# A change to a kernel

A Trainium2 kernel in raw Bass. Each change is traced through the code before it is run; then its result is given, and at the end why.

## The inputs

The reference program's inputs, by name, type and shape:

~~~text
x: float32 [8, 1024, 128]
adj: int32 [1024, 1024]
L0_gnn_Wq: float32 [128, 128]
L0_gnn_bq: float32 [128]
L0_gnn_Wk: float32 [128, 128]
L0_gnn_bk: float32 [128]
L0_gnn_Wv: float32 [128, 128]
L0_gnn_bv: float32 [128]
L0_gnn_Wo: float32 [128, 128]
L0_gnn_bo: float32 [128]
L0_gnn_gamma: float32 [128]
L0_gnn_beta: float32 [128]
L1_gnn_W: float32 [4, 128, 32]
L1_gnn_a: float32 [4, 64]
L2_gnn_W: float32 [8, 128, 16]
L2_gnn_a_src: float32 [8, 16]
L2_gnn_a_dst: float32 [8, 16]
L2_gnn_beta_tilde: float32 []
L2_gnn_W_out: float32 [128, 128]
L3_gnn_W1: float32 [128, 128]
L3_gnn_W2: float32 [128, 128]
L3_gnn_W3: float32 [128, 128]
~~~

## The kernel

This version passes the check below. Parts that the changes do not touch are left out, as marked.

~~~python
from contextlib import ExitStack
import concourse.bass as bass
from concourse import mybir
F32 = mybir.dt.float32
F32R = mybir.dt.float32r
BF16 = mybir.dt.bfloat16
I32 = mybir.dt.int32
F8 = mybir.dt.float8e4
ALU = mybir.AluOpType
ACT = mybir.ActivationFunctionType
AX = mybir.AxisListType
RMAX = bass.bass_isa.ReduceOp.max
# ... lines 13 to 15 left out
T = N // P
# ... lines 17 to 24 left out
class Core:
    def __init__(self, nc, ctx):
# ... lines 27 to 31 left out
        self.h_t = sb("h_t", [P, N], F32)
# ... lines 33 to 53 left out
class Norm:
# ... lines 55 to 93 left out
    def act_h_t(self, eng, n):
        eng.wait_ge(self.h_turned, self.upto(n))
        eng.activation(self.c.h_t[:, :], self.aux[:, :], ACT.Copy).then_inc(self.h_t_ready, 1)
# ... lines 97 to 119 left out
def project_nodes(eng, out, h_t, w):
    for t in range(T):
        ins = eng.matmul(out[:, t, :], h_t[:, t * P:(t + 1) * P], w, start=True, stop=True)
    return ins
def project_rows(eng, out, w, h_t):
    for i in range(2):
        ins = eng.matmul(out[:, i * HALF:(i + 1) * HALF], w, h_t[:, i * HALF:(i + 1) * HALF],
                         start=True, stop=True)
    return ins
def layer0(c, x_in, adj_t, w):
    nc = c.nc
    H, DH = 4, F // 4
# ... lines 132 to 135 left out
    with ExitStack() as ctx:
# ... lines 137 to 157 left out
        u = c.h_t[:, 0:HALF].rearrange("p (t f) -> p t f", t=4)
# ... lines 159 to 186 left out
        def _(sp):
# ... lines 188 to 216 left out
            def stage(b, par, first, more):
                if more:
# ... lines 219 to 221 left out
        def _(pool):
# ... lines 223 to 255 left out
            def stage(b, par, first, more):
                for i in range(STEPS):
                    if not (first and i < 9):
                        add(b, i)
                    if more:
                        if i == 1:
                            nm.pool_rstd(pool, b + 1)
                        elif i == 8:
# ... lines 264 to 276 left out
        def _(pe):
# ... lines 278 to 281 left out
            def turn(n, par):
# ... lines 283 to 285 left out
            def q(n):
                pe.wait_ge(nm.h_t_ready, nm.upto(n))
                project_rows(pe, aux, wq[:, :], c.h_t).then_inc(q_projected, 1)
            def k(n):
                pe.wait_ge(q_split, n + 1)
                project_rows(pe, aux, wk[:, :], c.h_t).then_inc(k_projected, 1)
            def vv(n):
                pe.wait_ge(k_split, n + 1)
                project_nodes(pe, aux_t, c.h_t, wv[:, :]).then_inc(v_projected, 1)
            def prepare(n, par):
                turn(n, par)
# ... lines 297 to 319 left out
            def values(b, par, i):
# ... lines 321 to 337 left out
            def stage(b, par, first, more):
# ... lines 339 to 344 left out
                for i in range(STEPS):
# ... lines 346 to 350 left out
                    if not (first and i == 0):
                        sums(before[0], before[2])
                        values(*before)
                    if more or i + 1 < STEPS:
# ... lines 355 to 360 left out
                    if more:
                        if i == 4:
                            turn(n, 1 - par)
                        elif i == 6:
                            q(n)
                        elif i == 8:
                            k(n)
                        elif i == 12:
                            vv(n)
                    if i == 14:
                        if more:
# ... lines 372 to 374 left out
            def tail():
# ... lines 376 to 378 left out
                values(B - 1, 1, STEPS - 1)
# ... lines 380 to 390 left out
        def _(act):
# ... lines 392 to 395 left out
            def h_t(n):
# ... lines 397 to 408 left out
            def prepare(n, par):
                nm.act_h(act, n, par)
                h_t(n)
# ... lines 412 to 419 left out
            def exps(b, i, hp):
# ... lines 421 to 429 left out
            def stage(b, par, first, more):
                n = b + 1
                for i in range(STEPS):
                    if i >= 2:
                        copy_chunk(b, i - 2)
                    elif not first:
                        copy_chunk(b - 1, i + STEPS - 2)
                    exps(b, i, 0)
                    exps(b, i, 1)
                    if more:
# ... lines 440 to 444 left out
                        elif i == 5:
                            h_t(n)
                        elif i == 7:
                            q(n)
                        elif i == 11:
# ... lines 450 to 456 left out
        def _(dve):
# ... lines 458 to 532 left out
            def weigh(b, i):
# ... lines 534 to 536 left out
                values = chunk[:, j, :]
                dve.tensor_tensor(ctx_sb[:, half, :] if j == 0 else values, values, ctx_ps[:, :],
# ... lines 539 to 571 left out
            def stage(b, par, first, more):
# ... lines 573 to 575 left out
                elif isinstance(b, int) and b == 1:
                    dve.wait_ge(x_loaded[2], 16 * (B - 2))
                for i in range(STEPS):
# ... lines 579 to 583 left out
                    elif i == 0 and not first:
                        invert(b - 1, 1)
                    clip(b, i, 1)
                    if not first:
                        if i == 2:
                            residual(b - 1, 1 - par, 0)
                        elif i == 4:
                            update(b - 1, 0)
                        elif i == 14:
                            residual(b - 1, 1 - par, 1)
                        elif i == 15:
                            update(b - 1, 1)
                    if more:
                        if i == 0:
                            nm.dve_stats(dve, n)
                        elif i == 1:
                            nm.dve_moments(dve, n)
                        elif i == 7:
                            low(n, q_hi, bq, q_split)
                        elif i == 11:
                            low(n, k_hi, bk, k_split)
                        elif i == 13:
                            v_out(n, 1 - par)
            def tail():
                for i in range(9):
# ... lines 609 to 611 left out
                    elif i == 4:
# ... lines 613 to 617 left out
def additive_layer(c, layer, w):
    nc = c.nc
    H = HEADS[layer]
# ... lines 621 to 630 left out
    with ExitStack() as ctx:
# ... lines 632 to 694 left out
            flat = parts[par][:, :, :, :, :, :].rearrange("p t h q k c -> p (t h q k c)").bitcast(BF16)
            return flat.rearrange("p (n two) -> p n two", two=2)[:, :, 1].rearrange(
                "p (t h q c) -> p t h q c", t=T, h=H, q=3)
        def pieces(slot, b, par, first, more, far, soon, later, opening):
            if first:
                for step, n in opening.get(slot, ()):
                    step(n, n % 2)
                return
            if more:
                for step in soon.get(slot, ()):
                    step(b + 1, 1 - par)
            if far:
                for step in later.get(slot, ()):
                    step(b + 2, par)
        @block.sync
        def _(sp):
            sp.dma_start(wv[:, :], w["wv"]).then_inc(loaded, 16)
            if layer == 2:
                sp.dma_start(w_out[:, :], w["w_out_t"]).then_inc(loaded, 16)
            if layer == 1:
                for t in range(T):
                    sp.dma_start(adj_in[t], w["adj_t"][t * P:(t + 1) * P, :]).then_inc(adj_loaded, 16)
            sp.sem_inc(row_stored, 16)
            def store_rows(n, par):
                sp.wait_ge(row_ready, n + 2)
                sp.dma_start(s_dram[par], s_row[:, :]).then_inc(row_stored, 16)
            def stage(b, par, first, more, far):
                sp.wait_ge(row_stored, 16 * b + 32)
                for h in range(H):
                    if more and H == 8 and h == H - 1:
                        store_rows(b + 1, 1 - par)
                    wait_apart(c, sp, steep_ready, SC * (H * b + h + 1))
                    sp.wait_ge(own_ready, OWN * (H * b + h + 1))
                    sp.dma_start(s_all[:, h % 2, :], s_dram[par, h, :].partition_broadcast(P)).then_inc(s_loaded[h % 2], 16)
                if more and H == 4:
                    store_rows(b + 1, 1 - par)
            walk_ahead(sp, lambda: store_rows(0, 0), stage)
        @block.gpsimd
        def _(pool):
            def rstd(n):
                if not (isinstance(n, int) and n == 0):
                    pool.wait_ge(nm.h_ready, nm.upto(n) - 1)
                nm.pool_rstd(pool, n)
            def top_all(n):
                wait_apart(c, pool, top_partial, n + 1)
                pool.partition_all_reduce(top[:, :], top_part[:, :], P, RMAX).then_inc(top_ready, 1)
            def prepare():
                rstd(0)
                top_all(0)
                rstd(1)
            def stage(b, par, first, more, far):
                if first:
                    top_all(1)
                if far:
                    rstd(b + 2)
                    top_all(b + 2)
            walk_ahead(pool, prepare, stage)
        @block.tensor
        def _(pe):
            pe.sem_inc(acc_summed, RING * READS)
            pe.wait_ge(loaded, 16 * layer)
            def turn(n, par):
                pe.wait_ge(row_ready, n + 1)
                nm.pe_turn(pe, n, par)
            def values(n, par):
                pe.wait_ge(nm.h_t_ready, nm.upto(n))
                project_nodes(pe, aux_t, c.h_t, wv[:, :]).then_inc(v_projected, 1)
            def columns(n, par):
                pe.wait_ge(wh_ready, n + 1)
                for t in range(T):
                    ins = pe.matmul(aux[:, t * 2 * H:(t + 1) * 2 * H], c.h_t[:, t * P:(t + 1) * P],
                                    wa[:, :, :].rearrange("p k h -> p (k h)"), start=True, stop=True)
                ins.then_inc(sd_projected, 1)
            def rows(n, par):
                pe.wait_ge(sd_ready, n + 1)
                for i in range(2):
                    ins = pe.matmul(aux[0:H, i * HALF:(i + 1) * HALF], wa[:, 0, :],
                                    c.h_t[:, i * HALF:(i + 1) * HALF], start=True, stop=True)
                ins.then_inc(row_projected, 1)
            def prepare():
# ... lines 775 to 783 stand in the diff
                           9: [(turn, 2)], 11: [(values, 2)], 13: [(columns, 2)], 15: [(rows, 2)]}
            def bases(b, par):
                for it in range(T):
                    if it >= 2:
                        wait_apart(c, pe, base_ready, T * b + it - 1)
                    for jt in range(T):
                        ins = pe.matmul(post[:, it % 2, 0:H * 3 * W1].rearrange("p (h k c) -> p h k c", h=H, k=3),
                                        c.edge[:, jt, it * P:(it + 1) * P], halves(par)[:, jt, :, :, W1:2 * W1],
                                        start=(jt == 0), stop=(jt == T - 1))
                    ins.then_inc(base_summed, 1)
            def head(b, par, h, its):
                x = H * b + h
                if its[0] == 0:
                    wait_apart(c, pe, g_ready, 2 * x + 2)
                for it in its:
                    k = it // PER
                    if it % PER == 0:
                        wait_apart(c, pe, acc_read, READS * x + k + 1)
                    bank, o = (READS * h + k) % 4, (it % PER) * NS
                    for jt in range(T):
                        ins = pe.matmul(acc[:, bank, o:o + NS], g[:, h % RING, jt, it * P:(it + 1) * P],
                                        halves(par)[:, jt, h, :, :].rearrange("p q c -> p (q c)"),
                                        start=(jt == 0), stop=(jt == T - 1))
                    if it % PER == PER - 1:
                        ins.then_inc(acc_summed, 1)
            def out_turn(b):
                pe.wait_ge(out_ready, b + 1)
                for t in range(T):
                    ins = pe.transpose(post_t[:, t, :], out[:, t, :], c.ident[:, :])
                ins.then_inc(out_turned, 1)
            def out_project(b):
                pe.wait_ge(out_t_ready, b + 1)
                project_nodes(pe, post_t, out_t, w_out[:, :]).then_inc(out_projected, 1)
            def stage(b, par, first, more, far):
                for h in range(H):
                    if h == 0:
                        wait_apart(c, pe, parts_ready, b + 1)
                    head(b, par, h, range(MID))
                    pieces(2 * h + 1, b, par, first, more, far, {}, later, opening)
                    head(b, par, h, range(MID, T))
                    if h == 2:
                        bases(b, par)
                    pieces(2 * h + 2, b, par, first, more, far, {}, later, opening)
                    if layer == 2 and not first:
                        if h == 3:
                            pe.wait_ge(base_ready, T * b + T)
                            out_turn(b - 1)
                        elif h == 4:
                            out_project(b - 1)
            def tail():
                if layer == 2:
                    out_turn(B - 1)
                    out_project(B - 1)
            walk_ahead(pe, prepare, stage, tail)
        @block.scalar
        def _(act):
            act.sem_inc(row_ready, 1)
            act.sem_inc(steep_ready, 2 * SC)
            def copy(out_ap, in_ap, done):
                act.activation(out_ap, in_ap, ACT.Copy).then_inc(done, 1)
            def h(n, par):
                nm.act_h(act, n, par)
            def h_t(n, par):
                nm.act_h_t(act, n)
            def wh_out(n, par):
                act.wait_ge(v_projected, n + 1)
                if not (isinstance(n, int) and n == 0):
                    act.wait_ge(vals_ready, n)
                copy(wh[:, :, :, :].rearrange("p t h d -> p (t h d)"), aux[:, :], wh_ready)
            def row_out(n, par):
                act.wait_ge(row_projected, n + 1)
                act.wait_ge(row_stored, 16 * n + 16)
                copy(s_row[:, :], aux[0:H, :], row_ready)
            def exps(n, par):
                act.wait_ge(z_parts, n + 1)
                prior = {"bias": c.prior[:, 0:1]} if layer == 2 else {}
                act.activation(keyf[:, :, :, 0], dz[:, :, :], ACT.Exp, **prior)
                act.activation(keyf[:, :, :, 1], dz[:, :, :], ACT.Exp, scale=0.2, **prior).then_inc(factors, 1)
            def ratios(n, par):
                if not (isinstance(n, int) and n < 2):
                    act.wait_ge(downs, n - 1)
                act.activation(ratio[par][:, :, :], z_ratio[:, :, :], ACT.Exp).then_inc(ratio_ready, 1)
            def prepare():
                for step in (h, h_t, wh_out, row_out, exps, ratios):
                    step(0, 0)
                h(1, 1)
# ... lines 870 to 877 stand in the diff
                opening = {2: [(h_t, 1)], 4: [(wh_out, 1)], 8: [(row_out, 1)], 10: [(exps, 1), (h, 2)],
                           11: [(ratios, 1)], 14: [(h_t, 2)]}
            def compare(b, par, h, jt):
                if h == 0 and jt == 0:
                    wait_apart(c, act, d_ready, b + 1)
                act.activation(g[:, h % RING, jt, :], s_all[:, h % 2, :], ACT.Relu,
                               bias=steep_d[par][:, jt, h:h + 1], scale=STEEP, saturate=False).then_inc(steep_ready, 1)
            def neg_exp(b):
                act.wait_ge(neg_ready, b + 1)
                act.activation(neg[:, :, :], neg[:, :, :], ACT.Exp).then_inc(exp_ready, 1)
            def out_t_copy(b):
                act.wait_ge(out_turned, b + 1)
                copy(out_t[:, :], post[:, :, :].rearrange("p a n -> p (a n)"), out_t_ready)
            def stage(b, par, first, more, far):
                for h in range(H):
                    act.wait_ge(s_loaded[h % 2], 16 * (H // 2) * b + 16 * (h // 2) + 16)
                    wait_apart(c, act, acc_summed, READS * (H * b + h + 1))
                    for jt in range(SC):
                        compare(b, par, h, jt)
                        if jt == SC // 2 - 1:
                            pieces(2 * h + 1, b, par, first, more, far, soon, later, opening)
                    pieces(2 * h + 2, b, par, first, more, far, soon, later, opening)
                    if not first:
                        if layer == 1 and h == 3:
                            neg_exp(b - 1)
                        elif layer == 2 and h == 4:
                            out_t_copy(b - 1)
            walk_ahead(act, prepare, stage, lambda: neg_exp(B - 1) if layer == 1 else out_t_copy(B - 1))
        @block.vector
        def _(dve):
            dve.sem_inc(own_ready, 2 * OWN)
            dve.sem_inc(acc_read, (4 // READS) * READS)
            def stats(n, par):
                nm.dve_stats(dve, n)
                if not (isinstance(n, int) and n == 0):
                    dve.wait_ge(nm.offset_done, nm.upto(n) - 1)
                nm.dve_moments(dve, n)
            def sd_out(n, par):
                dve.wait_ge(sd_projected, n + 1)
                dve.tensor_copy(sd[:, :, :, :].rearrange("p t k h -> p (t k h)"), aux[:, 0:T * 2 * H]).then_inc(sd_ready, 1)
                dve.wait_ge(sd_ready, n + 1)
                dve.tensor_reduce(top_part[:, :], sd[:, :, 1, :].rearrange("p t h -> p h t"), AX.X,
                                  ALU.max).then_inc(top_partial, 1)
                dve.tensor_scalar(steep_d[par][:, :, :], sd[:, :, 1, :], STEEP, None, ALU.mult)
                dve.tensor_scalar(minus_d[par][:, :, :], sd[:, :, 1, :], -1.0, None, ALU.mult).then_inc(d_ready, 1)
            def zs(n, par):
                dve.wait_ge(top_ready, n + 1)
                if not (isinstance(n, int) and n == 0):
                    dve.wait_ge(ratio_ready, n)
                all_top = top[:, :].unsqueeze(1).to_broadcast([P, T, H])
                dve.tensor_tensor(z[:, :, :], sd[:, :, 0, :], all_top, ALU.add).then_inc(z_ready, 1)
                dve.tensor_tensor(dz[:, :, :], sd[:, :, 1, :], all_top, ALU.subtract)
                dve.wait_ge(z_ready, n + 1)
                dve.tensor_scalar(z_ratio[:, :, :], z[:, :, :], -0.8, MAX_SPREAD, ALU.mult, ALU.min).then_inc(z_parts, 1)
            def weigh(n, par):
                dve.wait_ge(factors, n + 1)
                dve.wait_ge(wh_ready, n + 1)
                to = parts[par][:, :, :, 0, :, :].rearrange("p t h k c -> p (t h) k c")
                f = keyf[:, :, :, :].rearrange("p t h k -> p (t h) k")
                for k in range(2):
                    dve.tensor_tensor(to[:, :, k, 0:DH], wh[:, :, :, :].rearrange("p t h d -> p (t h) d"),
                                      f[:, :, k:k + 1].to_broadcast([P, T * H, DH]), ALU.mult)
                dve.tensor_copy(to[:, :, :, DH], f).then_inc(vals_ready, 1)
            def cut(par, k):
                return halves(par)[:, :, :, k, :].rearrange("p t h c -> p (t h) c")
            def rest(n, par):
                dve.wait_ge(vals_ready, n + 1)
                dve.tensor_tensor(part(par, 1), part(par, 0), cut(par, 0), ALU.subtract).then_inc(rest_ready, 1)
            def last_rest(n, par):
                dve.wait_ge(rest_ready, n + 1)
                dve.tensor_tensor(part(par, 2), part(par, 1), cut(par, 1), ALU.subtract).then_inc(parts_ready, 1)
            def prepare():
                stats(0, 0)
                sd_out(0, 0)
                stats(1, 1)
                for step in (zs, weigh, rest, last_rest):
                    step(0, 0)
                if layer == 1:
                    dve.wait_ge(adj_loaded, 16 * T)
                    for t in range(T):
                        ins = dve.tensor_scalar(c.edge[:, t, :], adj_in[t], 0, EDGE, ALU.is_gt, ALU.mult, saturate=False)
                    ins.then_inc(edge_ready, 1)
                    dve.wait_ge(edge_ready, 1)
            if H == 4:
                soon = {2: [zs], 4: [weigh], 5: [rest], 6: [last_rest]}
                later = {1: [stats], 8: [sd_out]}
                opening = {4: [(sd_out, 1)], 5: [(zs, 1), (stats, 2)], 6: [(weigh, 1)], 7: [(rest, 1)],
                           8: [(last_rest, 1), (sd_out, 2)]}
            else:
                soon = {2: [zs], 6: [weigh], 8: [rest], 10: [last_rest]}
                later = {1: [stats], 16: [sd_out]}
                opening = {6: [(sd_out, 1)], 8: [(zs, 1), (stats, 2)], 11: [(weigh, 1)], 13: [(rest, 1)],
                           15: [(last_rest, 1)], 16: [(sd_out, 2)]}
            def own(b, par, h):
                x = H * b + h
                dve.wait_ge(s_loaded[h % 2], 16 * (H // 2) * b + 16 * (h // 2) + 16)
                wait_apart(c, dve, acc_summed, READS * (x + 1))
                for jt in range(SC, T):
                    dve.tensor_scalar(g[:, h % RING, jt, :], s_all[:, h % 2, :], minus_d[par][:, jt, h:h + 1], EDGE,
                                      ALU.is_gt, ALU.mult, saturate=False).then_inc(own_ready, 1)
            def mask(b, h, half):
                x = H * b + h
                if half == 0:
                    dve.wait_ge(steep_ready, SC * x + 2 * SC + MID)
                else:
                    dve.wait_ge(steep_ready, SC * x + 3 * SC)
                    dve.wait_ge(own_ready, OWN * x + 3 * OWN)
                some = slice(MID * half, MID * half + MID)
                both = g[:, h % RING, some, :].rearrange("p t n -> p (t n)").bitcast(I32)
                dve.tensor_tensor(both, both, c.edge[:, some, :].rearrange("p t n -> p (t n)").bitcast(I32),
                                  ALU.bitwise_and).then_inc(g_ready, 1)
            def read_sums(b, par, h):
                for k in range(READS):
                    dve.wait_ge(acc_summed, READS * (H * b + h) + RING * READS + k + 1)
                    dve.tensor_reduce(sums[par][:, h, PER * k:PER * k + PER, :, :].rearrange("p i k c -> p i (k c)"),
                                      acc[:, (READS * h + k) % 4, 0:PER * NS].rearrange("p (i k c) -> p i c k", i=PER, k=3),
                                      AX.X, ALU.add).then_inc(acc_read, 1)
            def read_base(b, its):
                for it in its:
                    dve.wait_ge(base_summed, T * b + it + 1)
                    dve.tensor_reduce(base[:, it, :, :],
                                      post[:, it % 2, 0:H * 3 * W1].rearrange("p (h k c) -> p h c k", h=H, k=3),
                                      AX.X, ALU.add).then_inc(base_ready, 1)
            def combine(b, par):
                dve.wait_ge(acc_read, 4 + READS * H * (b + 1))
                dve.wait_ge(base_ready, T * (b + 1))
                up, low = sums[par][:, :, :, 0, :], sums[par][:, :, :, 1, :]
                dve.tensor_tensor(low, base[:, :, :, :].rearrange("p t h c -> p h t c"), low,
                                  ALU.subtract).then_inc(lows, 1)
                dve.wait_ge(lows, b + 1)
                dve.wait_ge(ratio_ready, b + 1)
                dve.tensor_tensor(low, low, ratio[par][:, :, :].rearrange("p t h -> p h t").unsqueeze(3).to_broadcast(
                    [P, H, T, W1]), ALU.mult).then_inc(downs, 1)
                dve.wait_ge(downs, b + 1)
                dve.tensor_tensor(up, up, low, ALU.add).then_inc(totals, 1)
            def post_a(b, par):
                dve.wait_ge(totals, b + 1)
                dve.reciprocal(inv[:, :, :], sums[par][:, :, :, 0, DH]).then_inc(inverted, 1)
                dve.wait_ge(inverted, b + 1)
                dve.tensor_tensor(out[:, :, :].rearrange("p t (h d) -> p h t d", h=H), sums[par][:, :, :, 0, 0:DH],
                                  inv[:, :, :].unsqueeze(3).to_broadcast([P, H, T, DH]), ALU.mult).then_inc(out_ready, 1)
                if layer == 1:
                    dve.wait_ge(out_ready, b + 1)
                    dve.tensor_scalar(neg[:, :, :], out[:, :, :], 0.0, None, ALU.min).then_inc(neg_ready, 1)
            def post_b(b):
                xb = c.x[:, b, :, :]
                if layer == 1:
                    dve.scalar_tensor_tensor(out=xb, in0=out[:, :, :], scalar=0.0, in1=xb, op0=ALU.max,
                                             op1=ALU.add).then_inc(x_relu, 1)
                    dve.wait_ge(x_relu, b + 1)
                    dve.wait_ge(exp_ready, b + 1)
                    dve.scalar_tensor_tensor(out=xb, in0=neg[:, :, :], scalar=-1.0, in1=xb, op0=ALU.add,
                                             op1=ALU.add).then_inc(x_updated, 1)
                else:
# ... lines 1032 to 1055 stand in the diff
                            combine(b - 1, 1 - par)
                            post_a(b - 1, 1 - par)
                        elif h == (3 if H == 4 else 6):
                            post_b(b - 1)
            def tail():
                read_sums(B - 1, 1, H - 1)
                combine(B - 1, 1)
                post_a(B - 1, 1)
                post_b(B - 1)
            walk_ahead(dve, prepare, stage, tail)
    return sems
def additive_layer_wide(c, layer, w, sems):
    nc = c.nc
    H = HEADS[layer]
    DH = F // H
    STEPS = 5
    L = f"w{layer}"
    free = iter(sems)
    sem = lambda: next(free)
    with ExitStack() as ctx:
        sb = lambda name, shape, dt=F32: c.sb(name + L, shape, dt, ctx)
        wv, w_out, out_t = sb("wv", [P, F]), sb("w_out", [P, F]), sb("out_t", [P, N])
        adj_in = sb("adj_in", [P, 2, N], I32)
        bias = sb("bias", [P, T, N], BF16)
        wh, sd = sb("wh", [P, T, H, DH]), sb("sd", [P, T, 2, H])
        d_row, d_all = sb("d_row", [H, N]), sb("d_all", [P, N])
        z, zt = sb("z", [P, N]), sb("zt", [P, T, P])
        top, leaky_top, shift = sb("top", [P, 1]), sb("leaky_top", [P, 1]), sb("shift", [P, 1])
        total, inv = sb("total", [P, 1]), sb("inv", [P, 1])
        out, neg = sb("out", [P, T, H, DH]), sb("neg", [P, T, F])
        t_ps = c.ps("t_ps" + L, [P, N], ctx)
        o_ps = c.ps("o_ps" + L, [P, HALF], ctx)
        aux = c.ps("aux" + L, [P, N], ctx)
        aux_t = aux[:, :].rearrange("p (t f) -> p t f", t=T)
        d_dram = nc.dram_tensor("d_rows" + L, (H, N), F32, kind="Internal").ap()
        out_f = out[:, :, :, :].rearrange("p t h d -> p t (h d)")
        nm = Norm(c, layer, aux)
        loaded, adj_loaded, adj_used = sem(), sem(), sem()
        v_projected, wh_ready, sd_projected, sd_ready, row_projected, row_ready, row_stored, d_loaded = (
            sem() for _ in range(8))
        shaped, exp_done, turned, copied, pv_done, inverted, out_done = (sem() for _ in range(7))
        end_a, end_b, end_c, x_updated = (sem() for _ in range(4))
        block = ctx.enter_context(nc.Block())
        def graphs(eng, graph, tile):
            with eng.Fori(0, B) as b:
                graph(b, False)
                with eng.Fori(0, H) as h:
                    n = H * b + h
                    for t in range(T):
                        tile(T * n + t, n, h, t)
                graph(b, True)
        @block.sync
        def _(sp):
            sp.sem_inc(row_stored, 16)
            sp.dma_start(wv[:, :], w["wv"]).then_inc(loaded, 16)
            if layer == 2:
                sp.dma_start(w_out[:, :], w["w_out_t"]).then_inc(loaded, 16)
            for i in range(2 * T):
                src = (w["adj"], w["adj_t"])[i // T]
                if i < (2 * T if layer == 1 else T):
                    if i >= 1:
                        sp.wait_ge(adj_used, i)
                    sp.dma_start(adj_in[:, i % 2, :], src[(i % T) * P:(i % T + 1) * P, :]).then_inc(adj_loaded, 16)
            def graph(b, end):
                if not end:
                    sp.wait_ge(row_ready, b + 1)
                    sp.dma_start(d_dram, d_row[:, :]).then_inc(row_stored, 16)
                    wait_apart(c, sp, row_stored, 16 * b + 32)
            def tile(m, n, h, t):
                if t == 0:
                    wait_apart(c, sp, out_done, m + 1)
                    sp.dma_start(d_all[:, :], d_dram[bass.ds(h, 1), :].to_broadcast([P, N])).then_inc(d_loaded, 16)
            graphs(sp, graph, tile)
        @block.gpsimd
        def _(pool):
            with pool.Fori(0, B) as b:
                nm.pool_rstd(pool, b)
        @block.tensor
        def _(pe):
            pe.sem_inc(turned, 1)
            pe.sem_inc(pv_done, 1)
            pe.wait_ge(loaded, 16 * layer)
            def graph(b, end):
                if not end:
# ... lines 1140 to 1142 left out
                    project_nodes(pe, aux_t, c.h_t, wv[:, :]).then_inc(v_projected, 1)
                    pe.wait_ge(wh_ready, b + 1)
                    for t in range(T):
                        ins = pe.matmul(aux[:, t * 2 * H:(t + 1) * 2 * H], c.h_t[:, t * P:(t + 1) * P],
# ... lines 1147 to 1149 left out
                    for i in range(2):
                        ins = pe.matmul(aux[0:H, i * HALF:(i + 1) * HALF], c.wa[layer][:, 1, :],
                                        c.h_t[:, i * HALF:(i + 1) * HALF], start=True, stop=True)
                    ins.then_inc(row_projected, 1)
                elif layer == 2:
# ... lines 1155 to 1174 left out
        def _(act):
            act.sem_inc(copied, 1)
            def graph(b, end):
# ... lines 1178 to 1186 left out
                elif layer == 1:
# ... lines 1188 to 1262 left out
def layer3(c, x_out, adj, w):
    nc = c.nc
    Q = 4
    with ExitStack() as ctx:
# ... lines 1267 to 1297 left out
        def _(sp):
# ... lines 1299 to 1307 left out
            def stage(b, par, first, more):
# ... lines 1309 to 1313 left out
        def _(pool):
            def stage(b, par, first, more):
                if more:
# ... lines 1317 to 1319 left out
        def _(pe):
            pe.wait_ge(loaded, 48)
            pe.matmul(o_ps[:, 0:F], w1_t[:, :], w2_t[:, :], start=True, stop=True).then_inc(w12_projected, 1)
            def turn(n, par):
# ... lines 1324 to 1331 left out
            def prepare(n, par):
                for step in (turn, q_rows):
                    step(n, par)
            table = {4: turn, 6: q_rows}
# ... lines 1336 to 1351 left out
            def values(k, quad, par, some):
# ... lines 1353 to 1368 left out
            def step(b, par, i, first):
# ... lines 1370 to 1372 left out
                if i in (1, 2) and not first:
                    values(2 * b - 1, 1, 1 - par, i - 1)
                elif i in (5, 6):
                    values(2 * b, 0, par, i - 5)
# ... lines 1377 to 1380 left out
                elif i == 7:
                    project(2 * b)
            def stage(b, par, first, more):
                pe.wait_ge(q_ready, b + 1)
                for i in range(T):
                    step(b, par, i, first)
                    if more and i in table:
                        table[i](b + 1, 1 - par)
            def tail():
                turn_weights(T * B - 1, (T + 1) % 2)
                for some in range(2):
                    values(2 * B - 1, 1, 1, some)
# ... lines 1393 to 1395 left out
        def _(act):
# ... lines 1397 to 1402 left out
            def h_t(n, par):
# ... lines 1404 to 1408 left out
            def prepare(n, par):
                for step in (h, h_t, q_out):
                    step(n, par)
            table = {2: h, 4: h_t, 6: q_out}
            def exps(m, i):
# ... lines 1414 to 1433 left out
            def step(b, i, first):
                m = T * b + i
                if i < T:
                    exps(m, i)
# ... lines 1438 to 1441 left out
                elif i == 6:
                    o_copy(2 * b)
                elif i == 3 and not first:
                    scaled(2 * b - 1, 1)
                elif i == 7:
                    scaled(2 * b, 0)
            def stage(b, par, first, more):
                for i in range(T):
                    step(b, i, first)
                    if more and i in table:
# ... lines 1452 to 1458 left out
        def _(dve):
# ... lines 1460 to 1470 left out
            def mask(m, i):
                a = i % 2
                wait_apart(c, dve, s_ready, m + 1)
                dve.tensor_tensor_reduce(z[:, a, :], s_ps[:, :], bias[:, i, :], 1.0, -3.0e38, ALU.add, ALU.max,
                                         top[:, a:a + 1]).then_inc(biased, 1)
                dve.wait_ge(biased, m + 1)
                dve.tensor_scalar(minus[:, a:a + 1], top[:, a:a + 1], -1.0, None, ALU.mult).then_inc(minus_ready, 1)
                dve.scalar_tensor_tensor(out=z[:, a, :], in0=z[:, a, :], scalar=0.2, in1=z[:, a, :], op0=ALU.mult,
                                         op1=ALU.max).then_inc(leaky, 1)
                dve.wait_ge(minus_ready, m + 1)
                dve.scalar_tensor_tensor(out=shift[:, a:a + 1], in0=top[:, a:a + 1], scalar=-0.2,
                                         in1=minus[:, a:a + 1], op0=ALU.mult, op1=ALU.min).then_inc(shift_ready, 1)
# ... lines 1483 to 1493 left out
            def step(b, i, first):
                m = T * b + i
                if i < T:
                    mask(m, i)
# ... lines 1498 to 1501 left out
                elif i == 5:
# ... lines 1503 to 1505 left out
                elif i == 0 and not first:
                    update(2 * b - 2, b - 1, 0)
            def stage(b, par, first, more):
                for i in range(T):
                    step(b, i, first)
                    if more and i in table:
# ... lines 1512 to 1574 left out
~~~

## The check

Each version is built for the chip and then run in the instruction-level simulator with its race detector on. The run must end, and the outputs must be finite and agree with the reference within bounds. A version can fail by a data race, a semaphore race, a deadlock, NaN or inf, wrong values, a read of memory that it has not written, or a refusal by the build. The simulator fills memory that was never written with NaN and refuses most reads of bytes that still belong to an earlier tile.

## Change 1, to the kernel above

~~~diff
--- before.py
+++ after.py
@@ -775,9 +775,9 @@
                 for step in (turn, values, columns, rows):
                     step(0, 0)
             if H == 4:
-                later = {2: [turn], 4: [values], 5: [columns], 7: [rows]}
+                later = {2: [turn], 4: [values], 5: [columns], 8: [rows]}
                 opening = {1: [(turn, 1)], 2: [(values, 1)], 3: [(columns, 1)], 4: [(rows, 1)],
-                           6: [(turn, 2)], 7: [(values, 2)], 8: [(columns, 2), (rows, 2)]}
+                           5: [(turn, 2)], 7: [(values, 2)], 8: [(columns, 2), (rows, 2)]}
             else:
                 later = {6: [turn], 9: [values], 13: [columns], 15: [rows]}
                 opening = {1: [(turn, 1)], 3: [(values, 1)], 5: [(columns, 1)], 7: [(rows, 1)],
@@ -870,8 +870,8 @@
             if H == 4:
                 later = {6: [h], 8: [h_t]}
                 soon = {1: [wh_out], 5: [row_out], 6: [exps], 7: [ratios]}
-                opening = {2: [(h_t, 1)], 3: [(wh_out, 1)], 5: [(row_out, 1)], 6: [(exps, 1), (h, 2)],
-                           7: [(ratios, 1)], 8: [(h_t, 2)]}
+                opening = {2: [(h_t, 1)], 3: [(wh_out, 1)], 6: [(row_out, 1)],
+                           8: [(exps, 1), (h, 2), (ratios, 1), (h_t, 2)]}
             else:
                 later = {8: [h], 12: [h_t]}
                 soon = {1: [wh_out], 4: [row_out], 7: [exps], 10: [ratios]}
@@ -1032,25 +1032,30 @@
                     dve.wait_ge(out_projected, b + 1)
                     dve.tensor_tensor(xb, xb, post_t, ALU.add).then_inc(x_updated, 1)
                 dve.wait_ge(x_updated, b + 1)
+            def ready(b, par, h):
+                own(b, par, h)
+                mask(b, h, 0)
+                mask(b, h, 1)
             def stage(b, par, first, more, far):
+                if first:
+                    ready(b, par, 0)
                 for h in range(H):
-                    own(b, par, h)
-                    if h == 3:
-                        read_base(b, (0, 1))
-                    mask(b, h, 0)
-                    if h == 3:
-                        read_base(b, (2, 3))
+                    if h + 1 < H:
+                        ready(b, par, h + 1)
+                    elif more:
+                        ready(b + 1, 1 - par, 0)
                     if h > 0:
                         read_sums(b, par, h - 1)
                     elif not first:
                         read_sums(b - 1, 1 - par, H - 1)
                     if h == 3:
-                        read_base(b, (4, 5))
+                        read_base(b, (0, 1))
                     pieces(2 * h + 1, b, par, first, more, far, soon, later, opening)
-                    mask(b, h, 1)
+                    if h == 3:
+                        read_base(b, (2, 3, 4, 5))
+                    pieces(2 * h + 2, b, par, first, more, far, soon, later, opening)
                     if h == 3:
                         read_base(b, (6, 7))
-                    pieces(2 * h + 2, b, par, first, more, far, soon, later, opening)
                     if not first:
                         if h == 1:
                             combine(b - 1, 1 - par)
~~~

### Trace

1. Hunks in order.
 - PE, `H == 4` tables: steady `rows` goes from slot 7 to 8; opening `(turn, 2)` goes from 6 to 5. PSUM `aux` is touched, with `row_projected` and `h_turned`.
 - ACT, `H == 4` opening: `row_out(1)` goes from 5 to 6; `exps(1)`, `h(2)`, `ratios(1)` and `h_t(2)` all land in slot 8. `s_row`, `keyf`, `ratio` and `c.h_t` are touched.
 - DVE, `stage`: new `ready(b, par, h)` runs `own` and both `mask` halves. It now runs one head ahead of the loop, and the last head prepares head 0 of `b + 1`. `read_sums` follows it, and `read_base` is regrouped as (0,1), (2..5), (6,7). `g`, `s_all`, `minus_d`, `steep_ready`, `own_ready`, `g_ready`, `base_ready` and `acc_read` are touched.

2. Constants. `HEADS` is left out. The `H == 4` tables exist, and layer 2 does `out_project(b - 1)` at `h == 4`, so layer 2 needs more than four heads and layer 1 is the one with H = 4. `read_base` covers 0 to 7, so T = 8. RING is not printed. `columns` at PE slot 5 (middle of head 2) waits for `wh_ready`, which in the steady state comes from `wh_out` in ACT slot 1 of the next stage. With RING = 2 that compare would wait for head 2 itself, so RING is 4, which also suits `h % RING` across stages.

3. Does `own` one head early overwrite `g` still in use? For x + 1 it waits for `acc_summed` at READS*(x + 2). With a preset of RING*READS that means head x - 3 is done, the previous user of `g[:, (x + 1) % 4]`. Closed by `wait_apart(c, dve, acc_summed, READS * (x + 1))`.

4. Is `s_all` safe? SP reloads slot x % 2 only after `steep_ready` SC*(x + 1) and `own_ready` OWN*(x + 1). Both have presets for two heads, so compares and `own` of x - 2 are done. Those waits are unchanged, and head x + 1 needs only `own` of x - 1, which an earlier iteration issued.

5. `ready(b + 1, 1 - par, 0)` reads `minus_d[1 - par]`. In stage 0 the writer is `sd_out(1)` in DVE slot 4, the end of h = 1; the read is at h = 3. In between, `rest(1)` at slot 7 has not yet run, but `zs(1)` waits on `z_ready`, raised by a later DVE instruction, at slot 5. `sd_out(2)` writes `steep_d[0]` and `minus_d[0]` in slot 8, after the h = 3 masks waited for compares of the following stage's head 0. No overwrite is seen.

6. New ordering rule: DVE iteration h cannot leave `ready(h + 1)` until ACT finishes the compares of head h + 1. The second mask waits `dve.wait_ge(steep_ready, SC * x + 3 * SC)`, which is all SC compares. ACT runs its odd piece in the middle of those compares, at `jt == SC // 2 - 1`. So ACT slots up to 2h + 3 must finish with DVE pieces only up to 2h done, and before `read_sums(h - 1)` of that iteration.

7. Stage 0, H = 4, h = 0. `ready(0)` passes with no piece in the way. `ready(1)` needs ACT slot 2 `h_t(1)` and slot 3 `wh_out(1)`. PE runs head 0: slot 1 `turn(1)` (`row_ready` 2 from `row_out(0)`), slot 2 `values(1)`. Those feed both ACT pieces; `vals_ready` 1 came from `weigh(0)` in `prepare`. Passes.

8. h = 1. `ready(2)` needs ACT slots 4 and 5, now empty. `read_sums(0)` passes, head 1 begins, `columns(1)` runs at slot 3, and DVE slot 4 `sd_out(1)` gets `sd_projected` 2. PE slot 4 `rows(1)` then has `sd_ready` 2.

9. h = 2. `ready(3)` needs ACT slot 6 `row_out(1)`: `row_projected` 2 from step 8, `row_stored` 32 from the first store. Passes. `read_sums(1)` passes. Slot 5 is `zs(1)` and `stats(2)`. Slot 6 `weigh(1)` waits for `factors` 2, from `exps(1)` in ACT slot 8. ACT has finished compares 3, and `z_parts` 2 is there, so `exps(1)` runs. Passes. ACT goes on with `h(2)` and `ratios(1)`. `h_t(2)` needs `turn(2)` from PE slot 5, in the middle of head 2. That needs `row_ready` 3 and `h(2)`, both present.

10. h = 3 of stage 0. DVE issues `ready(1, 1, 0)` first, with x = 4. The second mask needs all compares of x = 4. ACT enters stage 1, h = 0: the compares up to `SC // 2 - 1`, then piece slot 1 with `soon = {1: [wh_out], ...}`, which is `wh_out(2)`. It does `act.wait_ge(v_projected, n + 1)`, that is 3. Values 1 and 2 came from `values(0)` and `values(1)`. Who makes the third?

11. The third is `values(2)`, in the PE opening as `7: [(values, 2)]`. Slot 7 is `2 * h + 1` with h = 3, so it comes after the first half of head 3. Before it PE must pass `if h == 2: bases(b, par)`. There `it = 2` waits `base_ready` for T*0 + 2 - 1 = 1. The only increment of `base_ready` is `read_base`; the printed `sem_inc` presets do not include it, and `combine` waits for exactly T*(b + 1).

12. Where is that read now? `read_base(b, (0, 1))` sits at `h == 3` after `ready(b + 1, 1 - par, 0)` and after `read_sums`. So DVE waits for ACT's compares of x = 4, ACT waits for `v_projected` 3, PE waits for `base_ready` 1, and DVE has yet to issue that read. The cycle is closed. Should SC // 2 compares satisfy the first mask, the second still needs the full SC.

13. Is there an escape? Could PE reach slot 7 another way? Its queue is in program order, and `bases` stands before head 3. Head 3 also waits for `acc_read` READS*3 + 1, which for four-pass heads needs `read_sums(2)`, again behind the same `ready`. Could ACT's `wh_out(2)` be skipped? Stage 1 must have `more`, since the opening prepares n = 2. In the old order stage 0's `read_base`, `read_sums(2)` and slots 7 and 8 all preceded the first mask of stage 1, so the ring did not exist.

14. Steady state, H = 4: `values(b + 2)` is at slot 4, before `bases`, so ACT slot 1 of the next stage is fed in time. For H = 8, `values` is at PE slot 9, behind `bases`, but DVE has read the bases at h = 3, well before h = 7. There `wh_out` is fed, and opening `(values, 2)` at slot 11 likewise precedes the last head. Only the H = 4 opening fails.

15. Weighing. `g`, `s_all` and `minus_d` close on printed waits, so no race is met sooner. The stall in stage 0 of layer 1 does not depend on timing: every link is an in-order queue or a semaphore with one producer. What stays unseen includes `walk_ahead` and `HEADS`, both inferred from their printed uses. The forecast is that the run will stop with DVE, ACT and PE waiting on each other.

Verdict before the run: it deadlocks (chance of passing: 4 in 100).

### Result

The version deadlocked.

~~~text
DeadlockException: Deadlock detected!
simulate(): machine quiescent with 6 timeline(s) still parked — deadlock:
  Core 0: ACT waits for PE, PE waits for DVE, DVE waits for ACT.
  The program has branches, so an instruction said to be still to come may never run.
  Core 0: ACT is stuck at I-9254 (EventSemaphore, just before kernel.py:843): v_projected1 (Sem158) is 2 and must be >= 3. PE I-6958 (Matmult, kernel.py:122) would add 1, but comes 96 instructions after I-6853, where PE is stuck; 4 more instructions would add to it.
  Core 0: PE is stuck at I-6853 (EventSemaphore, just before kernel.py:790): base_ready1 (Sem178) is 0 and must be >= 1. DVE I-9901 (TensorReduce, kernel.py:998) would add 1, but comes 7 instructions after I-9888, where DVE is stuck; 47 more instructions would add to it.
  Core 0: DVE is stuck at I-9888 (TensorTensor, kernel.py:987): steep_ready1 (Sem179) is 45 and must be >= 46. ACT I-9256 (Activation, kernel.py:883) would add 1, but comes 2 instructions after I-9254, where ACT is stuck; 136 more instructions would add to it.
  Core 0: SP is stuck at I-6326 (EventSemaphore, just before kernel.py:728): steep_ready1 (Sem179) is 45 and must be >= 49. ACT I-9256 (Activation, kernel.py:883) would add 1, but comes 2 instructions after I-9254, where ACT is stuck; 136 more instructions would add to it.
  Core 0: PL is stuck at I-6491 (EventSemaphore, just before kernel.py:740): top_partial1 (Sem167) is 2 and must be >= 3. ACT I-11410 (Activation, kernel.py:1200) would add 1, but comes 291 instructions after I-9254, where ACT is stuck; 11 more instructions would add to it.
~~~

## Trying a fix

Steps 10 to 12 found this ring: `v_projected1` 2 of 3, `base_ready1` 0 of 1, `steep_ready1` 45 of 46. DVE is in the first mask of x = 4. Step 14's claim fails: with H = 8, `ready(4)` needs opening `row_out(1)`, whose `rows(1)` also stands behind `bases(0)`. Sums and six bases must precede `ready`.

~~~diff
--- before.py
+++ after.py
@@ -1041,8 +1041,4 @@
                     ready(b, par, 0)
                 for h in range(H):
-                    if h + 1 < H:
-                        ready(b, par, h + 1)
-                    elif more:
-                        ready(b + 1, 1 - par, 0)
                     if h > 0:
                         read_sums(b, par, h - 1)
@@ -1050,8 +1046,10 @@
                         read_sums(b - 1, 1 - par, H - 1)
                     if h == 3:
-                        read_base(b, (0, 1))
+                        read_base(b, (0, 1, 2, 3, 4, 5))
+                    if h + 1 < H:
+                        ready(b, par, h + 1)
+                    elif more:
+                        ready(b + 1, 1 - par, 0)
                     pieces(2 * h + 1, b, par, first, more, far, soon, later, opening)
-                    if h == 3:
-                        read_base(b, (2, 3, 4, 5))
                     pieces(2 * h + 2, b, par, first, more, far, soon, later, opening)
                     if h == 3:
~~~

Six base reads let PE finish `bases`, since `it = 7` waits for the sixth; `read_sums(2)` frees the banks of head 3. Then `values(2)` feeds `wh_out(2)`, and `ready` can pass. The next head is still prepared while PE has the current one. The risk is a new wait of `read_sums` on a PE piece that needs a later `own`; the printed tables show none. Left-out helpers and PE's partly printed H = 8 opening remain unchecked. Chance of passing: 85 in 100.

The patched version passed the check.

The run confirms that the order of sums, six bases, then `ready` ends the deadlock; it was not run on a chip. The patch cures the fault but adds more order than needed: `read_sums` precedes `ready` at every h, so those masks lose their head start on the sums. "Sums and six bases must precede `ready`" is too wide: H = 4 needs two of `read_sums(2)`'s four reads, H = 8 none of them. These counts take READS as 4 for H = 4 and as 2 for H = 8; the lines that set it are left out. The PE opening for H = 8 is not partly printed: the diff shows its first line and the listing shows the rest.

## Why change 1 failed

The rule comes from the code: a wait must not stand ahead, in its own queue, of an increment that its producer needs first, directly or through other engines. Before the change stage 0's `read_base`, `read_sums(2)` and late pieces all stood ahead of the first mask of stage 1, which kept the ring open.

A chip would hang too. The Trainium skill's TensorE page says the Scalar and Vector queues are strict FIFO and TensorE pulls only weight loads ahead; its hang page lists unsatisfiable semaphore waits as a cause.

The trace in hindsight. The forecast was right, and steps 10 to 12 decided it. Step 14 is false where it says that only the H = 4 opening fails. By the printed code the H = 8 opening would close a like ring at `ready(0, 0, 4)`; the run stopped in the H = 4 layer first, and the patched version mends both at the one place. Step 12 left open whether the first mask would pass; the counts settle it, since ACT had made 3 compares of x = 4 and MID is 4, so DVE stopped in the first mask. Step 2 inferred H = 4 for layer 1 and RING = 4 without the left-out lines; ACT's wait for `v_projected` 3 in the middle of the compares of x = 4 fits H = 4, since with H = 8 `wh_out(2)` would come in x = 8; the message does not give RING. Step 5's `minus_d` argument leans on a later Vector instruction's semaphore; the failing run issued that read, in `own` ahead of the stuck mask, with no race reported, but stopped before any later write of `minus_d`; `sd_out(2)` writes `minus_d[0]`, not the `minus_d[1]` read there. The patched version still reads `minus_d` at h = 3 ahead of slot 7, reaches the later writes of both buffers, and passed.

To carry over. When a consumer's work is hoisted one iteration ahead, within a stage or across its boundary, list what the producer must do before and in the middle of the awaited work, and check that none of it depends on an instruction now queued behind the hoisted wait, the opening stage's tables included.
